# A change to a kernel

A Trainium2 kernel in raw Bass. Each change is traced through the code before it is run; then its result is given, and at the end why.

## The inputs

From the reference program:

~~~python
kernel_name = 'mk_seq_preln_d1_jaxref_r8_46ca5b'
_drawn_inputs = setup_inputs
def setup_inputs(seed: int=0):
    np.random.seed(seed)
    _w = jnp.asarray
    def _L0_attn_setup():
        import jax, jax.numpy as jnp
        import numpy as np
        D_MODEL = 128
        N_HEADS = 16
        D_HIDDEN = 512
        BATCH = 2
        N_CTX = 256
        def _split_heads(t, n_heads):
            B, S, D = t.shape
            return t.reshape(B, S, n_heads, D // n_heads).transpose(0, 2, 1, 3)
        key = jax.random.key(seed)
        ks = jax.random.split(key, 4)
        scale = 0.02
        x = jax.random.normal(ks[0], (BATCH, N_CTX, D_MODEL), dtype=jnp.float32)
        Wk = jax.random.normal(ks[1], (D_MODEL, D_MODEL), dtype=jnp.float32) * scale
        bk = jnp.zeros((D_MODEL,), dtype=jnp.float32)
        Wv = jax.random.normal(ks[2], (D_MODEL, D_HIDDEN), dtype=jnp.float32) * scale
        bv = jnp.zeros((D_HIDDEN,), dtype=jnp.float32)
        Wf = jax.random.normal(ks[3], (D_HIDDEN, D_MODEL), dtype=jnp.float32) * scale
        bf = jnp.zeros((D_MODEL,), dtype=jnp.float32)
        return {'x': x, 'Wk': Wk, 'bk': bk, 'Wv': Wv, 'bv': bv, 'Wf': Wf, 'bf': bf}
    _L0_attn_in = _L0_attn_setup()
    def _L0_ffn_setup():
        import jax, jax.numpy as jnp
        import numpy as np
        B, N, DIM = (2, 256, 128)
        HEADS, DIM_HEAD, EXPERTS = (8, 64, 8)
        SCALE = DIM_HEAD ** (-0.5)
        key = jax.random.key(seed)
        ks = jax.random.split(key, 6)
        dim_inner = HEADS * DIM_HEAD
        return {'x': jax.random.normal(ks[0], (B, N, DIM), jnp.float32), 'w_q': jax.random.normal(ks[1], (DIM, dim_inner), jnp.float32) * 0.02, 'w_k': jax.random.normal(ks[2], (DIM, dim_inner), jnp.float32) * 0.02, 'w_gate': jax.random.normal(ks[3], (DIM, HEADS * EXPERTS), jnp.float32) * 0.02, 'value_experts': jax.random.normal(ks[4], (EXPERTS, HEADS, DIM, DIM_HEAD), jnp.float32) * 0.02, 'output_experts': jax.random.normal(ks[5], (EXPERTS, HEADS, DIM_HEAD, DIM), jnp.float32) * 0.02}
    _L0_ffn_in = _L0_ffn_setup()
    _d = {'L0_attn_x': _L0_attn_in['x'], 'L0_attn_Wk': _L0_attn_in['Wk'], 'L0_attn_bk': _L0_attn_in['bk'], 'L0_attn_Wv': _L0_attn_in['Wv'], 'L0_attn_bv': _L0_attn_in['bv'], 'L0_attn_Wf': _L0_attn_in['Wf'], 'L0_attn_bf': _L0_attn_in['bf'], 'L0_ffn_w_q': _L0_ffn_in['w_q'], 'L0_ffn_w_k': _L0_ffn_in['w_k'], 'L0_ffn_w_gate': _L0_ffn_in['w_gate'], 'L0_ffn_value_experts': _L0_ffn_in['value_experts'], 'L0_ffn_output_experts': _L0_ffn_in['output_experts']}
    _x0 = _d['L0_attn_x']
    _d['L0_attn_x'] = jax.random.normal(jax.random.fold_in(jax.random.key(seed), 1), (8, 512, 128), dtype=_x0.dtype)
    del _x0
    return _d
def setup_inputs(seed=0):
    import zlib
    import numpy as np
    out = dict(_drawn_inputs(seed))
    spreads = {'L0_attn_bk': (0.0, 0.8), 'L0_attn_bv': (0.0, 0.738), 'L0_attn_bf': (0.0, 0.1)}
    factors = {'L0_attn_Wk': 8.0,
     'L0_attn_Wv': 8.0,
     'L0_attn_Wf': 5.086,
     'L0_ffn_w_q': 8.0,
     'L0_ffn_w_k': 8.0,
     'L0_ffn_w_gate': 8.0,
     'L0_ffn_value_experts': 8.0,
     'L0_ffn_output_experts': 8.0}
    for name, (base, spread) in spreads.items():
        noise = np.random.default_rng([zlib.crc32(name.encode()), seed]).standard_normal(out[name].shape)
        drawn = base * np.exp(spread * noise) if base else spread * noise
        out[name] = jnp.asarray(drawn.astype(out[name].dtype))
    for name, factor in factors.items():
        out[name] = (out[name] * factor).astype(out[name].dtype)
    return out
~~~

## The kernel

This version passes the check below. Parts that the changes do not touch are left out, as marked.

~~~python
import concourse.bass as bass
from concourse import mybir
from contextlib import ExitStack
from dataclasses import dataclass
F32 = mybir.dt.float32
F32R = mybir.dt.float32r
BF16 = mybir.dt.bfloat16
U32 = mybir.dt.uint32
ALU = mybir.AluOpType
ACT = mybir.ActivationFunctionType
AX = mybir.AxisListType
B, S, D = 8, 512, 128
P = 128
T = S // P
E = 8
HEADS = {"A": 16, "F": 8}
DV = {"A": 32, "F": 64}
GROUPS = 4
HG = {k: HEADS[k] // GROUPS for k in "AF"}
SPLIT_AT = 2
STAGES = 3
TILES = (((3, 0),), ((1, 0), (0, 256)), ((2, 0),))
EXP_LN = "natural_log_exp_and_others"
UNITS = {k: GROUPS * STAGES * HG[k] for k in "AF"}
NST = GROUPS * STAGES
DH = D // HEADS["A"]
SLICES = T
PARTS = 3
STACK = PARTS * PARTS * DH
KROWS = 96
NEG, POS = -3.0e38, 3.0e38
JUNK = 3
GS = 7
STEPS = {"A": 4, "F": 3}
EPS = 1e-5
SCALE = 0.125
RESTACK = {"A": 2 * PARTS + 1, "F": 2}
SENDS = 12
WRITES = 2 * PARTS
MROWS = {"A": PARTS, "F": 2}
BANK = {("F", "xT", 0): 0, ("F", "gate", 0): 4, ("F", "gmT", 0): 4, ("A", "xT", 0): 0, ("A", "K", 0): 0,
# ... lines 42 to 46 left out
VALUES = [(2 * p + t, e) for p in range(T // 2) for e in range(E) for t in range(2)]
VALUES_AT = {p: range(*r) for p, r in enumerate(((0, 0), (0, 12), (12, 22), (22, T * E)))}
MAX_FROM, NEGATE_AT, TRANSPOSE_AT = 20, 27, 30
N_MAX = 2 * STAGES * HG["F"]
MAX_AT = {MAX_FROM + n: range(N_MAX * n // (T * E - MAX_FROM), N_MAX * (n + 1) // (T * E - MAX_FROM))
          for n in range(T * E - MAX_FROM)}
def choices(n):
    return sum(e > 0 for t, e in VALUES[:n])
TURN = E
def place(phases):
    at, u = {}, 0
    for phase, steps, first, units in phases:
        at.update({(phase, n): [] for n in range(steps)})
        for m in range(units):
            at[phase, first + m * (steps - first) // units].append(u)
            u += 1
    assert u == T * E - TURN
    return at
FIRST_AT = 12
FIRST = {FIRST_AT + n: (n,) for n in range(STAGES * HG["A"])}
OUTPUTS = place([("F", UNITS["F"], 14, 8), ("pre", STAGES * HG["A"], 0, 6), ("A", 3 * STAGES * HG["A"], 0, 10)])
PREP = {"stats": 24, "norm": 26, "xT": 28, "q0": 29, "q_rest": 30, "q1": 31, "q2": 32, "K": 32, "k0": 34, "k_rest": 35,
        "k1": 36, "k2": 37}
HOTS_AT = {("F", 1): 0, ("F", 4): 1, ("A", 0): 2, ("A", 4): 3}
# ... lines 71 to 74 left out
    def count(self, batch, n):
        return max(self.per * batch + n, 0)
def build(nc, x, wk, bk, wv, bv, wf, bf, wq, wkf, wg, ve, oe, ident, consts, out):
    ctx = ExitStack()
    with ctx:
        def sb(name, shape, dt=F32):
            return ctx.enter_context(nc.sbuf_tensor(name, shape, dt))
        def sem(name, per=1):
            return Tally(ctx.enter_context(nc.semaphore(name)), per)
# ... lines 84 to 90 left out
        wf_sb = sb("wf_sb", [P, GROUPS, D])
        hots = sb("hots", [P, 2, E, S], BF16)
        ident_sb = sb("ident_sb", [P, P])
        ident_b = sb("ident_b", [P, P], BF16)
# ... lines 95 to 108 left out
        val = sb("val", [P, T, S])
        osb = sb("osb", [P, GROUPS, S])
        pt = sb("pt", [P, 8, S])
        at = sb("at", [P, 2, S])
        y_sb = at[:, 1]
        gmt = sb("gmt", [64, S], BF16)
        masked = sb("masked", [P, JUNK, S])
# ... lines 116 to 126 left out
        zmax, zlow, zabs, lng = sb("zmax", [P, T * 8]), sb("zlow", [P, T * 8]), sb("zabs", [P, T * 8]), sb("lng", [P, T * 8])
        gflat = osb[:].rearrange("p a b -> p (a b)")
        g_s, g_w = gflat[:, 0:256], gflat[:, 256:512]
        hot = gflat[:, 768:1024].bitcast(U32)
        hot_b = gflat[:, 1024:1152].bitcast(BF16).rearrange("p (t c) -> p t c", c=64)
        ve_raw = oe_sb[:].rearrange("p (e c) d -> p e (c d)", e=E)
        hots_raw = hots[:].rearrange("p a e n -> p (a e n)").bitcast(F32)
        raw = {"wq": hots_raw[:, 0:512], "wkf": hots_raw[:, 512:1024], "wg": hots_raw[:, 1024:1088]}
        rest = xn["F"][:].rearrange("p t d -> p (t d)")
        osb3 = masked[:, 0]
        def part(n):
            return masked[:, n // 2, :].bitcast(BF16)[:, (n % 2) * S:(n % 2) * S + S]
        def by_head(ap):
            return ap.rearrange("p (a e) -> p a e", e=E)
        def bank(name):
            return ctx.enter_context(nc.psum_tensor(name, [P, S], F32))
# ... lines 143 to 146 left out
        parts_d = {n: nc.dram_tensor(f"parts_{n}", (PARTS, DH, HEADS["A"], S), BF16).ap() for n in "qk"}
        zeros_d = nc.dram_tensor("zeros_d", (4, 4096), F32).ap()
        ones_d = nc.dram_tensor("ones_d", (2, 4096), F32).ap()
        onesb_d = nc.dram_tensor("onesb_d", (PARTS, 8192), BF16).ap()
        v_d = nc.dram_tensor("v_d", (T, P, S), F32).ap()
        hot_d = nc.dram_tensor("hot_d", (64, S), BF16).ap()
# ... lines 153 to 157 left out
        def K2(name, a, f):
            return {"A": sem(name + "A", a), "F": sem(name + "F", f)}
# ... lines 160 to 186 left out
        moe1_ready, based, chosen, vf = (
            sem("moe1_ready", T * E), sem("based", T), sem("chosen", choices(T * E)), sem("vf", T))
        hot_out, at_done, at_used = sem("hot_out", 16), sem("at_done", T * E), sem("at_used", T * E)
        hots_in = [sem(f"hots_in{n}", 2 * 2 * 16) for n in range(2)]
        acc_copied, out_ready, y_done, y_out = (
            sem("acc_copied"), sem("out_ready"), sem("y_done"), sem("y_out", 16))
        block = ctx.enter_context(nc.Block())
        @block.sync
        def _(sp):
# ... lines 196 to 210 left out
            def parts_to_dram(a, name):
                first_part, ready = {"q": (0, (q1, q2, q3)), "k": (PARTS, (k1, k2, k3))}[name]
                for m in range(PARTS):
                    sp.wait_ge(ready[m].sem, ready[m].count(a, 1))
                    sp.dma_start(parts_d[name][m].rearrange("d h n -> h d n"), part(first_part + m)
                                 ).then_inc(parts_out.sem, 16)
# ... lines 217 to 252 left out
            def hots_to_dram(f):
                sp.wait_ge(gmt_done.sem, gmt_done.count(f, 1))
                if hots_in[1].count(f, 0):
                    sp.wait_ge(hots_in[1].sem, hots_in[1].count(f, 0))
                sp.dma_start(hot_d, gmt[:]).then_inc(hot_out.sem, 16)
            def layer_a(a):
# ... lines 259 to 273 left out
            def store(f):
                sp.wait_ge(y_done.sem, y_done.count(f, 1))
                sp.dma_start(out[f].rearrange("(t p) d -> p t d", p=P), y_sb.rearrange("p (t d) -> p t d", d=D)
                             ).then_inc(y_out.sem, 16)
# ... lines 278 to 310 left out
        def _(pe):
            mm = nc.tensor.matmul
            banks = [None] * 6
            def mm3(dst, lh, ll, rh, rl):
                mm(dst, lh, rh, start=True, stop=False)
                mm(dst, ll, rh, start=False, stop=False)
                return mm(dst, lh, rl, start=False, stop=True)
            def free(k, name, n, drained):
                i = BANK[(k, name, n)]
                if banks[i] is not None:
                    tally, *count = banks[i]
                    pe.wait_ge(tally.sem, tally.count(*count))
                banks[i] = drained
                return ps_m[i]
            def transposed(k, b):
                dst = free(k, "xT", 0, (xl_done[k], b, 1))
                for t in range(T):
                    pe.wait_ge(ln_xn[k].sem, ln_xn[k].count(b, t + 1))
                    last = nc.tensor.transpose(dst[:, t * P:t * P + P], xn[k][:, t, :], ident_sb[:])
                last.then_inc(xt_ready[k].sem, 1)
            def keys_a(a):
                pe.wait_ge(xl_done["A"].sem, xl_done["A"].count(a, 1))
                dst = free("A", "K", 0, (kf, a, 1))
                mm3(dst[:], wk_h[:], wk_l[:], xh[:], xl[:]).then_inc(k_ready.sem, 1)
            def values_a(a, ts):
                for t in ts:
                    dst = free("A", "V", t, (va, a, t + 1))
                    r = slice(t * P, t * P + P)
                    mm3(dst[:], xh[:, r], xl[:, r], wv_h[:], wv_l[:]).then_inc(v_ready.sem, 1)
# ... lines 340 to 372 left out
            def gates_transposed(f):
                dst = free("F", "gmT", 0, (gmt_done, f, 1))
                pe.wait_ge(gt_ready.sem, gt_ready.count(f, 1))
                for t in range(T):
                    last = nc.tensor.transpose(dst[:].bitcast(BF16)[0:64, t * P:t * P + P], hot_b[:, t, :], ident_b[:])
                last.then_inc(gt_made.sem, 1)
            def score(k, dst, h, rows, cols):
                (l1, l2), (r1, r2) = rows, cols
                if k == "A":
                    return mm(dst, l1[0:KROWS, h, l2], r1[0:KROWS, h, r2], start=True, stop=True)
                mm(dst, l1[0][:, h, l2], r1[0][:, h, r2], start=True, stop=False)
                return mm(dst, l1[1][0:KROWS, h, l2], r1[1][0:KROWS, h, r2], start=False, stop=True)
            Q = {"A": qs, "F": (s1q, s2q)}
            KK = {"A": ks, "F": (s1k, s2k)}
            def tile(n, m=1):
                return slice(n * P, (n + m) * P)
# ... lines 389 to 463 left out
            def product(f, u):
                if u == 0:
                    free("F", "acc", 0, (acc_copied, f, 1))
                pe.wait_ge(at_done.sem, at_done.count(f, u + 1))
                mm(ps_m[1][:], oe_sb[:, u], at[:, u % 2], start=u == 0, stop=u == T * E - 1).then_inc(at_used.sem, 1)
            def outputs(f, phase, n):
                for u in OUTPUTS[phase, n]:
                    if u >= 1:
                        product(f, u - 1)
            def outputs_end(f):
                dst = free("F", "out", 0, (y_done, f, 1))
                pe.wait_ge(acc_copied.sem, acc_copied.count(f, 1))
                for t in range(T):
                    last = nc.tensor.transpose(dst[:, t * P:t * P + P], at[:, 0, t * P:t * P + P], ident_sb[:])
                last.then_inc(out_ready.sem, 1)
            def attention_a(a):
                n_units = STAGES * HG["A"]
                for g in range(2):
                    if g == 0 and a > 0:
                        continue
                    pe.wait_ge(restacked_a[g].sem, restacked_a[g].count(a, 16 * RESTACK["A"]))
                    for n in range(n_units):
                        max_unit("A", a, g, n)
                        if a > 0:
                            outputs(a - 1, "pre", n)
                        if g == 1 and n == n_units // 2 - 1:
                            maxima_transposed("A", a, 0)
                for g in range(GROUPS):
                    if g + 2 < GROUPS:
                        pe.wait_ge(restacked_a[g + 2].sem, restacked_a[g + 2].count(a, 16 * RESTACK["A"]))
                    pe.wait_ge(mrow["A"][g % 2].sem, mrow["A"][g % 2].count(a, 16 * MROWS["A"] * (g // 2 + 1)))
                    for s in range(STAGES):
                        n = g * STAGES + s
                        for j in range(HG["A"]):
                            u = n * HG["A"] + j
                            score_unit("A", a, g, s, j)
                            if g + 2 < GROUPS:
                                max_unit("A", a, g + 2, s * HG["A"] + j)
                            if a > 0 and ("A", u) in OUTPUTS:
                                outputs(a - 1, "A", u)
                            if s == 1 and j == 0 and g + 1 < GROUPS:
                                maxima_transposed("A", a, g + 1)
                            if a + 1 < B and u == PREP["xT"]:
                                transposed("A", a + 1)
                            elif a + 1 < B and u == PREP["K"]:
                                keys_a(a + 1)
                        if n > 0:
                            weigh("A", a, n - 1)
                weigh("A", a, NST - 1)
            def attention_f(f):
                for g in range(GROUPS):
                    if g + 2 < GROUPS:
                        pe.wait_ge(pair_sent[g].sem, pair_sent[g].count(f, 2 * 16 * SENDS))
                    pe.wait_ge(mrow["F"][g % 2].sem, mrow["F"][g % 2].count(f, 16 * MROWS["F"] * (g // 2 + 1)))
                    for s in range(STAGES):
                        n = g * STAGES + s
                        for j in range(HG["F"]):
                            u = n * HG["F"] + j
                            score_unit("F", f, g, s, j)
                            if g + 2 < GROUPS:
                                max_unit("F", f, g + 2, s * HG["F"] + j)
                            outputs(f, "F", u)
                            if f + 1 < B:
                                if u == FIRST_AT:
                                    pe.wait_ge(restacked_a[0].sem, restacked_a[0].count(f + 1, 16 * RESTACK["A"]))
                                for m in FIRST.get(u, ()):
                                    max_unit("A", f + 1, 0, m)
                            if s == 1 and j == 0 and g + 1 < GROUPS:
                                maxima_transposed("F", f, g + 1)
                        if n == 1:
                            pe.wait_ge(vf.sem, vf.count(f, T))
                        if n > 0:
                            weigh("F", f, n - 1)
                weigh("F", f, NST - 1)
            def project_back(a, groups):
# ... lines 539 to 542 left out
                for g in groups:
                    for t in range(T):
                        if g == 0 and t == 0:
                            pe.wait_ge(gelu_done.sem, gelu_done.count(a, 1))
                        elif g == GROUPS - 1:
                            pe.wait_ge(gelu_done.sem, gelu_done.count(a, 2 + t))
                        o = osb3 if g == GROUPS - 1 else osb[:, g]
                        last = mm(dst[:, t * P:t * P + P], o[:, t * P:t * P + P], wf_sb[:, g],
                                  start=g == 0 and t == 0, stop=g == GROUPS - 1 and t == T - 1)
                if groups[-1] == GROUPS - 1:
                    last.then_inc(w_ready.sem, 1)
            def turn(a):
                f, first = a - 1, T * E - TURN
                if a + 1 < B:
                    pe.wait_ge(exp_done["A"].sem, exp_done["A"].count(a, UNITS["A"]))
                    values_a(a + 1, (0, 1))
                if f >= 0:
                    product(f, first - 1)
                    product(f, first)
                project_back(a, (0, 1, 2))
                if f >= 0:
                    product(f, first + 1)
                    product(f, first + 2)
                project_back(a, (3,))
                if a + 1 < B:
                    values_a(a + 1, (2, 3))
                if f >= 0:
                    for u in range(first + 3, T * E - 1):
                        product(f, u)
                transposed("F", a)
# ... lines 573 to 599 left out
        def _(act):
            copy = lambda dst, src: nc.scalar.activation(dst, src, ACT.Copy)
            def x_high(k, b):
                act.wait_ge(xt_ready[k].sem, xt_ready[k].count(b, 1))
                copy(xh[:], ps_m[BANK[(k, "xT", 0)]][:]).then_inc(xh_done[k].sem, 1)
            def q_part0(a):
                act.wait_ge(xt_ready["A"].sem, xt_ready["A"].count(a, 1))
                if a > 0:
                    if den_done["A"].count(a - 1, UNITS["A"]):
                        act.wait_ge(den_done["A"].sem, den_done["A"].count(a - 1, UNITS["A"]))
                copy(part(0), ps_m[BANK[("A", "xT", 0)]][:]).then_inc(q1.sem, 1)
                x_high("A", a)
            def q_part1(a):
                act.wait_ge(q_r.sem, q_r.count(a, 1))
                copy(part(1), rest).then_inc(q2.sem, 1)
            def k_part0(a):
                act.wait_ge(k_ready.sem, k_ready.count(a, 1))
                act.wait_ge(q3.sem, q3.count(a, 1))
                nc.scalar.activation(rest, ps_m[BANK[("A", "K", 0)]][:], ACT.Identity,
                                     bias=bk_sb[:, 0:1]).then_inc(kf.sem, 1)
                act.wait_ge(kf.sem, kf.count(a, 1))
                copy(part(3), rest).then_inc(k1.sem, 1)
            def k_part1(a):
                act.wait_ge(k_r.sem, k_r.count(a, 1))
                copy(part(4), rest).then_inc(k2.sem, 1)
            def values_a(a, ts):
                if a > 0:
                    if pv_done["A"].count(a - 1, NST):
                        act.wait_ge(pv_done["A"].sem, pv_done["A"].count(a - 1, NST))
                for t in ts:
                    act.wait_ge(v_ready.sem, v_ready.count(a, t + 1))
                    copy(val[:, t], ps_m[BANK[("A", "V", t)]][:]).then_inc(va.sem, 1)
# ... lines 632 to 640 left out
            def repeat_hots(f, p):
                if p == 0:
                    act.wait_ge(hot_out.sem, hot_out.count(f, 16))
                if at_done.count(f, max(p - 1, 0) * E):
                    act.wait_ge(at_done.sem, at_done.count(f, max(p - 1, 0) * E))
                for a in range(2):
                    row = hot_d[(2 * p + a) * E:(2 * p + a + 1) * E].rearrange("e n -> (e n)")
                    nc.scalar.dma_start(hots[64 * a:64 * a + 64, p % 2].rearrange("p e n -> p (e n)"),
                                        row.partition_broadcast(64)).then_inc(hots_in[p % 2].sem, 16)
            def sums(k, b, g):
                act.wait_ge(pv_done[k].sem, pv_done[k].count(b, (g + 1) * STAGES))
                if k == "A":
                    if at_done.count(b - 1, (g + 1) * E):
                        act.wait_ge(at_done.sem, at_done.count(b - 1, (g + 1) * E))
                    nc.scalar.activation(osb[:, g], ps_o[g % 2][:], ACT.Identity, bias=bv_sb[:, g:g + 1]
                                         ).then_inc(sums_out[k].sem, 1)
                else:
                    copy(osb[:, g], ps_o[g % 2][:]).then_inc(sums_out[k].sem, 1)
            def denominators(k, b, g, n):
                j, part_ = n // STAGES, n % STAGES
# ... lines 661 to 687 left out
            def attention(k, b):
                n_units = STAGES * HG[k]
                outs = b if k == "F" else b - 1
                for g in range(2):
                    if k == "F" or g == 1 or b == 0:
                        for n in range(n_units):
                            denominators(k, b, g, n)
                            if g == 1 and n == (4 if k == "F" else n_units // 2 - 1):
                                maxima(k, b, 0)
                        logs(k, b, g)
                if k == "F":
                    for sent in pair_sent:
                        act.wait_ge(sent.sem, sent.count(b, 2 * 16 * SENDS))
                for g in range(GROUPS):
                    if g == SPLIT_AT and k == "A" and b == 0:
                        expert_weights_high()
                    for s in range(STAGES):
                        n = g * STAGES + s
                        if outs >= 0 and (k, n) in HOTS_AT:
                            repeat_hots(outs, HOTS_AT[k, n])
                        if n >= 2:
                            act.wait_ge(pv_done[k].sem, pv_done[k].count(b, n - 1))
                        elif k == "A":
                            if pv_done["F"].count(b, 0):
                                act.wait_ge(pv_done["F"].sem, pv_done["F"].count(b, 0))
                        else:
                            act.wait_ge(pv_done["A"].sem, pv_done["A"].count(b, NST))
                        for j in range(HG[k]):
                            u, m = n * HG[k] + j, s * HG[k] + j
                            act.wait_ge(s_ready[k].sem, s_ready[k].count(b, u + 1))
                            c0, c1 = ((0, S), (0, 384), (P, S))[s]
                            nc.scalar.activation(pt[:, (n % 2) * 4 + j, 0:c1 - c0], ps_exp[u % 2][:, c0:c1],
                                                 ACT.Exp).then_inc(exp_done[k].sem, 1)
                            if m > 0 and g + 2 < GROUPS:
                                denominators(k, b, g + 2, m - 1)
                            elif m == 0 and 1 <= g and g + 1 < GROUPS:
                                denominators(k, b, g + 1, n_units - 1)
                                logs(k, b, g + 1)
                            if k == "F" and b + 1 < B:
                                for first in FIRST.get(u - 1, ()):
                                    denominators("A", b + 1, 0, first)
                            if s == 1 and j == 0 and g + 1 < GROUPS:
                                maxima(k, b, g + 1)
                            if k == "A" and b + 1 < B:
                                prepare(b + 1, u)
                        if s == 0 and g > 0:
                            sums(k, b, g - 1)
                if k == "F":
                    sums(k, b, GROUPS - 1)
                    if b + 1 < B:
                        for first in FIRST[NST * HG[k] - 1]:
                            denominators("A", b + 1, 0, first)
                        logs("A", b + 1, 0)
            def turn(a):
                g = GROUPS - 1
                act.wait_ge(sums_out["A"].sem, sums_out["A"].count(a, g))
                nc.scalar.activation(osb[:, 0:g], osb[:, 0:g], ACT.Gelu).then_inc(gelu_done.sem, 1)
                if a + 1 < B:
                    values_a(a + 1, (0, 1))
                act.wait_ge(pv_done["A"].sem, pv_done["A"].count(a, NST))
                if a + 1 < B:
                    act.wait_ge(parts_out.sem, parts_out.count(a + 1, 16 * WRITES))
                for t in range(T):
                    c = slice(t * P, (t + 1) * P)
                    nc.scalar.activation(osb3[:, c], ps_o[g % 2][:, c], ACT.Gelu, bias=bv_sb[:, g:g + 1]
                                         ).then_inc(gelu_done.sem, 1)
                nc.scalar.preload_act_table_set(EXP_LN)
                if a + 1 < B:
                    values_a(a + 1, (2, 3))
                x_high("F", a)
                if a > 0:
                    outputs_end(a - 1)
            def experts(f):
                act.wait_ge(gate_ready.sem, gate_ready.count(f, 1))
                nc.scalar.activation(g_s, ps_m[BANK[("F", "gate", 0)]][:, 0:256], ACT.Exp, scale=-1.0
                                     ).then_inc(gate_exp.sem, 1)
                for u in range(8):
                    act.wait_ge(qk_ready.sem, qk_ready.count(f, u + 1))
                    if u % 2 == 0 and u >= 4:
                        act.wait_ge(pair_sent[u // 2 % 2].sem, pair_sent[u // 2 % 2].count(f, 16 * SENDS))
                    nc.scalar.activation(pt[:, 4 * (u // 2 % 2) + 2 * (u % 2)].bitcast(F32R),
                                         ps_m[BANK[("F", "qk", u)]][:], ACT.Copy,
                                         scale=(SCALE, 1.0)[u % 2]).then_inc(qk_hi.sem, 1)
                    if u % 2 == 1:
                        for n in VALUES_AT[u // 2]:
                            t, e = VALUES[n]
                            if e == 0:
                                act.wait_ge(moe1_ready.sem, moe1_ready.count(f, n + 1))
                                if f + 1 < B:
                                    act.wait_ge(v_out[t].sem, v_out[t].count(f, 16))
                                copy(val[:, t], ps_m[BANK[("F", "moe1", n)]][:]).then_inc(based.sem, 1)
                    if u == 3:
                        act.wait_ge(gt_made.sem, gt_made.count(f, 1))
                        if hot_out.count(f, 0):
                            act.wait_ge(hot_out.sem, hot_out.count(f, 0))
                        copy(gmt[:], ps_m[BANK[("F", "gmT", 0)]][:].bitcast(BF16)[0:64, 0:S]).then_inc(gmt_done.sem, 1)
                        act.wait_ge(zabs_made.sem, zabs_made.count(f, 1))
                        nc.scalar.activation(zabs[:], zabs[:], ACT.Exp, scale=-1.0).then_inc(soft_made.sem, 1)
                        act.wait_ge(soft_made.sem, soft_made.count(f, 1))
                        nc.scalar.activation(zabs[:], zabs[:], ACT.Ln, bias=1.0).then_inc(soft_made.sem, 1)
            def outputs_end(f):
                act.wait_ge(at_used.sem, at_used.count(f, T * E))
                copy(at[:, 0], ps_m[BANK[("F", "acc", 0)]][:]).then_inc(acc_copied.sem, 1)
            def expert_weights_high():
                act.wait_ge(w_in[2].sem, w_in[2].count(0, 16 * 4))
                for dst, name in ((wq_h, "wq"), (wkf_h, "wkf"), (wg_h, "wg")):
                    copy(dst[:], raw[name]).then_inc(split_hi.sem, 1)
                copy(ve_h[:], ve_raw).then_inc(split_hi.sem, 1)
            nc.scalar.preload_act_table_set(EXP_LN)
            act.wait_ge(w_in[0].sem, w_in[0].count(0, 16 * 4))
            copy(wk_h[:], gflat[:, 0:128]).then_inc(split_hi.sem, 1)
            copy(wv_h[:], gflat[:, 128:640]).then_inc(split_hi.sem, 1)
            q_part0(0)
            q_part1(0)
            k_part0(0)
            k_part1(0)
            act.wait_ge(split_lo.sem, split_lo.count(0, 2))
            values_a(0, range(T))
            act.wait_ge(w_in[1].sem, w_in[1].count(0, 16 * 3))
            for b in range(B):
                attention("A", b)
                turn(b)
                experts(b)
                attention("F", b)
            repeat_hots(B - 1, 2)
            repeat_hots(B - 1, 3)
            outputs_end(B - 1)
        @block.gpsimd
        def _(pool):
            tt = nc.gpsimd.tensor_tensor
            def inverse_deviation(k, b):
                pool.wait_ge(ln_ve[k].sem, ln_ve[k].count(b, 1))
                tt(rstd[:], veps[:], half[:], ALU.pow).then_inc(ln_rs[k].sem, 1)
            def residual(a):
                pool.wait_ge(ln_xn["A"].sem, ln_xn["A"].count(a, T))
                if y_done.count(a - 1, 0):
                    pool.wait_ge(y_done.sem, y_done.count(a - 1, 0))
                r = x1[a % 2]
                tt(r[:], x_sb[:], xn["A"][:], ALU.add).then_inc(resid.sem, 1)
                pool.wait_ge(resid.sem, resid.count(a, 1))
                tt(r[:], r[:], bf_sb[:].unsqueeze(1).to_broadcast([P, T, D]), ALU.add).then_inc(resid.sem, 1)
            def attention(k, b):
                for n in range(NST):
                    if k == "A" and b + 1 < B and n * HG["A"] == PREP["stats"]:
                        inverse_deviation("A", b + 1)
                    pool.wait_ge(exp_done[k].sem, exp_done[k].count(b, (n + 1) * HG[k]))
                    s0, m = (n % 2) * 4, 2 if n % STAGES == 2 else 1
                    v = pt[:, s0:s0 + HG[k], 0:m * P].rearrange("p h (m c) -> p h m c", c=P)
                    nc.gpsimd.affine_select(out=v, in_=v, compare_op=ALU.is_ge, fill=0.0, base=0,
                                            pattern=[[0, HG[k]], [0, m], [1, P]], channel_multiplier=-1
                                            ).then_inc(causal[k].sem, 1)
            def gated_values(f):
                for t in range(T):
                    pool.wait_ge(chosen.sem, chosen.count(f, choices((t // 2 + 1) * 2 * E)))
                    v = val[:, t].rearrange("p (h k) -> p h k", k=64)
                    tt(v, v, gmax[:, t * 8:t * 8 + 8].unsqueeze(2).to_broadcast([P, 8, 64]), ALU.mult
                       ).then_inc(vf.sem, 1)
            def last_outputs(f, units):
                for u in units:
                    if u == T * E - TURN:
                        pool.wait_ge(at_done.sem, at_done.count(f, u))
                        pool.wait_ge(hots_in[1].sem, hots_in[1].count(f, 2 * 2 * 16))
                    pool.wait_ge(at_used.sem, at_used.count(f, u - 1))
                    tt(at[:, u % 2], osb[:, u // E], hots[:, u // E % 2, u % E], ALU.mult).then_inc(at_done.sem, 1)
            nc.gpsimd.memset(half[:], -0.5).then_inc(set_p.sem, 1)
            pool.wait_ge(set_p.sem, set_p.count(0, 1))
            inverse_deviation("A", 0)
            nc.gpsimd.memset(s2q[:].bitcast(F32), 0.0).then_inc(set_p.sem, 1)
            nc.gpsimd.memset(s2k[:].bitcast(F32), 0.0).then_inc(set_p.sem, 1)
            pool.wait_ge(set_v.sem, set_v.count(0, 2))
            nc.gpsimd.affine_select(out=mask[:, S - P:S], in_=mask[:, S - P:S], compare_op=ALU.is_ge, fill=NEG,
                                    base=0, pattern=[[-1, P]], channel_multiplier=1).then_inc(set_p.sem, 1)
            pool.wait_ge(w_in[1].sem, w_in[1].count(0, 16 * 3))
            residual(0)
            first = T * E - TURN
            for b in range(B):
                attention("A", b)
                if b > 0:
                    last_outputs(b - 1, range(first, first + 3))
                inverse_deviation("F", b)
                if b > 0:
                    last_outputs(b - 1, range(first + 3, T * E))
                gated_values(b)
                attention("F", b)
                if b + 1 < B:
                    residual(b + 1)
        @block.vector
        def _(dve):
            v = nc.vector
            def statistics(k, b, src):
                for t in range(T):
                    v.bn_stats(st[:, t, :], src[:, t, :]).then_inc(ln_st[k].sem, 1)
                for t in range(T):
                    dve.wait_ge(ln_st[k].sem, ln_st[k].count(b, t + 1))
                    v.bn_aggr(mv[:, t, :], st[:, t, :]).then_inc(ln_mv[k].sem, 1)
                dve.wait_ge(ln_mv[k].sem, ln_mv[k].count(b, T))
                v.tensor_scalar(veps[:], mv[:, :, 1], EPS, None, ALU.add).then_inc(ln_ve[k].sem, 1)
            def normalise(k, b, src):
                dve.wait_ge(ln_rs[k].sem, ln_rs[k].count(b, 1))
                for t in range(T):
                    v.tensor_scalar(xn[k][:, t, :], src[:, t, :], mv[:, t, 0:1], rstd[:, t:t + 1],
                                    ALU.subtract, ALU.mult).then_inc(ln_xn[k].sem, 1)
            def x_low(k, b):
                dve.wait_ge(xh_done[k].sem, xh_done[k].count(b, 1))
                v.tensor_tensor(xl[:], ps_m[BANK[(k, "xT", 0)]][:], xh[:].bitcast(F32), ALU.subtract
                                ).then_inc(xl_done[k].sem, 1)
            def q_rest(a):
                dve.wait_ge(q1.sem, q1.count(a, 1))
                dve.wait_ge(xh_done["A"].sem, xh_done["A"].count(a, 1))
                v.tensor_tensor(rest, ps_m[BANK[("A", "xT", 0)]][:], part(0), ALU.subtract).then_inc(q_r.sem, 1)
                x_low("A", a)
            def q_part2(a):
                dve.wait_ge(q2.sem, q2.count(a, 1))
                v.tensor_tensor(part(2), rest, part(1), ALU.subtract).then_inc(q3.sem, 1)
            def k_rest(a):
                dve.wait_ge(k1.sem, k1.count(a, 1))
                v.tensor_tensor(rest, rest, part(3), ALU.subtract).then_inc(k_r.sem, 1)
            def k_part2(a):
                dve.wait_ge(k2.sem, k2.count(a, 1))
                v.tensor_tensor(part(5), rest, part(4), ALU.subtract).then_inc(k3.sem, 1)
            def prepare(a, u):
                if u == PREP["stats"]:
                    dve.wait_ge(x_in.sem, x_in.count(a, 16))
                    statistics("A", a, x_sb)
                elif u == PREP["norm"]:
                    if resid.count(a - 1, 2):
                        dve.wait_ge(resid.sem, resid.count(a - 1, 2))
                    normalise("A", a, x_sb)
                elif u == PREP["q_rest"]:
                    q_rest(a)
                elif u == PREP["q2"]:
                    q_part2(a)
                elif u == PREP["k_rest"]:
                    k_rest(a)
                elif u == PREP["k2"]:
                    k_part2(a)
            def max_unit(k, b, g, n):
                j, part_ = n // STAGES, n % STAGES
                u = g * STAGES * HG[k] + n
                if u >= JUNK:
                    dve.wait_ge(den_done[k].sem, den_done[k].count(b, u - JUNK + 1))
                elif k == "F":
                    dve.wait_ge(w_ready.sem, w_ready.count(b, 1))
                    if b + 1 < B:
                        dve.wait_ge(parts_out.sem, parts_out.count(b + 1, 16 * WRITES))
                elif b > 0:
                    if den_done["F"].count(b, 0):
                        dve.wait_ge(den_done["F"].sem, den_done["F"].count(b, 0))
                else:
                    dve.wait_ge(parts_out.sem, parts_out.count(0, 16 * WRITES))
                dve.wait_ge(max_ready[k].sem, max_ready[k].count(b, u + 1))
                src = ps_max[u % 2]
                for t, c0 in TILES[part_]:
                    w = (t + 1) * P
                    last = v.tensor_tensor_reduce(out=masked[:, u % JUNK, c0:c0 + w], in0=src[:, c0:c0 + w],
                                                  in1=mask[:, S - w:S], scale=-1.0, scalar=POS, op0=ALU.add, op1=ALU.min,
                                                  accum_out=low[:, g % 2, 4 * j + t:4 * j + t + 1])
                last.then_inc(max_done[k].sem, 1)
            def negate(k, b, g):
                c = 4 * HG[k]
                r = nm_r[:, g % 2, 0:c]
                dve.wait_ge(max_done[k].sem, max_done[k].count(b, (g + 1) * STAGES * HG[k]))
                dve.wait_ge(ln_done[k].sem, ln_done[k].count(b, g + 1))
                if t_ready[k].count(b, g - 1):
                    dve.wait_ge(t_ready[k].sem, t_ready[k].count(b, g - 1))
                v.tensor_tensor(r, low[:, g % 2, 0:c], lnd[:, g % 2, 0:c], ALU.subtract).then_inc(neg_step[k].sem, 1)
                done = STEPS[k] * g + 1
                dve.wait_ge(neg_step[k].sem, neg_step[k].count(b, done))
                if k == "A":
                    a = [nm_a[:, g % 2, 16 * n:16 * n + 16] for n in range(PARTS)]
                    v.tensor_copy(a[0], r).then_inc(neg_step[k].sem, 1)
                    dve.wait_ge(neg_step[k].sem, neg_step[k].count(b, done + 1))
                    v.tensor_tensor(r, r, a[0], ALU.subtract).then_inc(neg_step[k].sem, 1)
                    dve.wait_ge(neg_step[k].sem, neg_step[k].count(b, done + 2))
                    v.tensor_copy(a[1], r).then_inc(neg_step[k].sem, 1)
                    dve.wait_ge(neg_step[k].sem, neg_step[k].count(b, done + 3))
                    v.tensor_tensor(a[2], r, a[1], ALU.subtract).then_inc(neg_ready[k].sem, 1)
                else:
                    a = [nm_f[:, g % 2, 8 * n:8 * n + 8] for n in range(2)]
                    dve.wait_ge(lng_made.sem, lng_made.count(b, 1))
                    v.tensor_tensor(r, r, lng[:, c * g:c * g + c], ALU.add).then_inc(neg_step[k].sem, 1)
                    dve.wait_ge(neg_step[k].sem, neg_step[k].count(b, done + 1))
                    v.tensor_copy(a[0].bitcast(F32R), r).then_inc(neg_step[k].sem, 1)
                    dve.wait_ge(neg_step[k].sem, neg_step[k].count(b, done + 2))
                    v.tensor_tensor(a[1].bitcast(F32R), r, a[0], ALU.subtract).then_inc(neg_ready[k].sem, 1)
            def choose(f, u):
                if u >= 2:
                    dve.wait_ge(at_used.sem, at_used.count(f, u - 1))
                else:
                    if y_out.count(f, 0):
                        dve.wait_ge(y_out.sem, y_out.count(f, 0))
                if u % E == 0:
                    p = u // E
                    dve.wait_ge(hots_in[p % 2].sem, hots_in[p % 2].count(f, 2 * 16 * (p // 2 + 1)))
                    dve.wait_ge(sums_out["F"].sem, sums_out["F"].count(f, p + 1))
                v.tensor_tensor(at[:, u % 2], osb[:, u // E], hots[:, u // E % 2, u % E], ALU.mult
                                ).then_inc(at_done.sem, 1)
            def outputs(f, phase, n):
                for u in OUTPUTS[phase, n]:
                    choose(f, u)
            def outputs_end(f):
                dve.wait_ge(out_ready.sem, out_ready.count(f, 1))
                v.tensor_tensor(y_sb, ps_m[BANK[("F", "out", 0)]][:],
                                x1[f % 2][:].rearrange("p t d -> p (t d)"), ALU.add).then_inc(y_done.sem, 1)
            def attention_a(a):
                n_units = STAGES * HG["A"]
                if a > 0:
                    negate("A", a, 0)
                for g in range(2):
                    if g == 0 and a > 0:
                        continue
                    for n in range(n_units):
                        max_unit("A", a, g, n)
                        if a > 0:
                            outputs(a - 1, "pre", n)
                        elif g == 1 and n == 2:
                            negate("A", 0, 0)
                for g in range(GROUPS):
                    if g == SPLIT_AT and a == 0:
                        expert_weights_low()
                    for s in range(STAGES):
                        for j in range(HG["A"]):
                            u, m = (g * STAGES + s) * HG["A"] + j, s * HG["A"] + j
                            if g + 2 < GROUPS:
                                max_unit("A", a, g + 2, m)
                            if a > 0 and ("A", u) in OUTPUTS:
                                outputs(a - 1, "A", u)
                            if m == 1 and g + 1 < GROUPS:
                                negate("A", a, g + 1)
                            if a + 1 < B:
                                prepare(a + 1, u)
            def attention_f(f):
                for g in range(GROUPS):
                    for s in range(STAGES):
                        for j in range(HG["F"]):
                            u, m = (g * STAGES + s) * HG["F"] + j, s * HG["F"] + j
                            if g + 2 < GROUPS:
                                max_unit("F", f, g + 2, m)
                            outputs(f, "F", u)
                            if f + 1 < B:
                                for first in FIRST.get(u, ()):
                                    max_unit("A", f + 1, 0, first)
                            if m == 1 and g + 1 < GROUPS:
                                negate("F", f, g + 1)
            def gate_ops(f):
                def step(n, ins):
                    ins.then_inc(gate_step.sem, 1)
                def after(n):
                    dve.wait_ge(gate_step.sem, gate_step.count(f, n))
                dve.wait_ge(gate_exp.sem, gate_exp.count(f, 1))
                dve.wait_ge(gate_ready.sem, gate_ready.count(f, 1))
                v.tensor_reduce(zmax[:], by_head(ps_m[BANK[("F", "gate", 0)]][:, 0:256]), AX.X, ALU.max
                                ).then_inc(gate_exp.sem, 1)
                step(1, v.tensor_scalar(g_w, g_s, 1.0, None, ALU.add))
                yield
                after(1)
                step(2, v.reciprocal(g_s, g_w))
                yield
                after(2)
                step(3, v.tensor_reduce(gmax[:], by_head(g_s), AX.X, ALU.max))
                yield
                after(3)
                step(4, v.tensor_tensor(by_head(g_w), by_head(g_s), gmax[:].unsqueeze(2).to_broadcast([P, T * 8, E]),
                                        ALU.is_ge))
                yield
                after(4)
                step(5, v.tensor_tensor(by_head(g_w), by_head(g_w), rank[:].unsqueeze(1).to_broadcast([P, T * 8, E]),
                                        ALU.mult))
                yield
                after(5)
                step(6, v.tensor_reduce(wmax[:], by_head(g_w), AX.X, ALU.max))
                yield
                after(6)
                step(7, v.tensor_tensor(by_head(hot), by_head(g_w), wmax[:].unsqueeze(2).to_broadcast([P, T * 8, E]),
                                        ALU.is_equal))
                yield
                after(7)
                v.tensor_copy(hot_b, hot.rearrange("p (t c) -> p t c", c=64)).then_inc(gt_ready.sem, 1)
                yield
            def log_gates(f):
                dve.wait_ge(gate_exp.sem, gate_exp.count(f, 2))
                v.tensor_scalar(zlow[:], zmax[:], 0.0, None, ALU.min).then_inc(low_gate.sem, 1)
                dve.wait_ge(low_gate.sem, low_gate.count(f, 1))
                v.scalar_tensor_tensor(out=zabs[:], in0=zlow[:], scalar=-2.0, in1=zmax[:], op0=ALU.mult,
                                       op1=ALU.add).then_inc(zabs_made.sem, 1)
            def log_gates_end(f):
                dve.wait_ge(soft_made.sem, soft_made.count(f, 2))
                v.tensor_tensor(lng[:].rearrange("p (h t) -> p h t", t=T),
                                zlow[:].rearrange("p (t h) -> p h t", t=T),
                                zabs[:].rearrange("p (t h) -> p h t", t=T), ALU.subtract).then_inc(lng_made.sem, 1)
            def experts(f):
                dve.wait_ge(x1_done.sem, x1_done.count(f, 1))
                statistics("F", f, x1[f % 2])
                normalise("F", f, x1[f % 2])
                x_low("F", f)
                gates = gate_ops(f)
                for u in range(8):
                    dve.wait_ge(qk_hi.sem, qk_hi.count(f, u + 1))
                    hi = pt[:, 4 * (u // 2 % 2) + 2 * (u % 2)]
                    lo = pt[:, 4 * (u // 2 % 2) + 2 * (u % 2) + 1]
                    v.scalar_tensor_tensor(out=lo.bitcast(F32R), in0=ps_m[BANK[("F", "qk", u)]][:],
                                           scalar=(SCALE, 1.0)[u % 2], in1=hi, op0=ALU.mult, op1=ALU.subtract
                                           ).then_inc(qk_lo.sem, 1)
                    if u == 0 and f > 0:
                        outputs_end(f - 1)
                    if u < 4:
                        next(gates)
                        next(gates)
                    if u == 0:
                        log_gates(f)
                    elif u == 5:
                        log_gates_end(f)
                    if u % 2 == 1:
                        expert_values(f, u // 2)
            def expert_values(f, pair):
                for n in VALUES_AT[pair]:
                    t, e = VALUES[n]
                    if e > 0:
                        dve.wait_ge(moe1_ready.sem, moe1_ready.count(f, n + 1))
                        if e == 1:
                            dve.wait_ge(based.sem, based.count(f, t + 1))
                        else:
                            dve.wait_ge(chosen.sem, chosen.count(f, choices(n - 1)))
                        pick = by_head(hot[:, t * 64:t * 64 + 64])[:, :, e:e + 1].to_broadcast([P, 8, 64])
                        v.copy_predicated(val[:, t].rearrange("p (h k) -> p h k", k=64), pick,
                                          ps_m[BANK[("F", "moe1", n)]][:].rearrange("p (h k) -> p h k", k=64)
                                          ).then_inc(chosen.sem, 1)
                    for u in MAX_AT.get(n, ()):
                        g, m = divmod(u, STAGES * HG["F"])
                        max_unit("F", f, g, m)
                    if n == NEGATE_AT:
                        negate("F", f, 0)
            def first_layer(a):
                dve.wait_ge(w_ready.sem, w_ready.count(a, 1))
                dve.wait_ge(resid.sem, resid.count(a, 2))
                r = x1[a % 2][:].rearrange("p t d -> p (t d)")
                v.tensor_tensor(r, ps_m[BANK[("A", "W", 0)]][:], r, ALU.add).then_inc(x1_done.sem, 1)
            def low_half(n, hi, lo, raw):
                dve.wait_ge(split_hi.sem, split_hi.count(0, n + 1))
                v.tensor_tensor(lo[:], raw, hi[:].bitcast(F32), ALU.subtract).then_inc(split_lo.sem, 1)
            def expert_weights_low():
                dve.wait_ge(w_in[2].sem, w_in[2].count(0, 16 * 4))
                for n, (hi, lo, name) in enumerate(((wq_h, wq_l, "wq"), (wkf_h, wkf_l, "wkf"), (wg_h, wg_l, "wg"))):
                    low_half(2 + n, hi, lo, raw[name])
                low_half(5, ve_h, ve_l, ve_raw)
            v.memset(nm_f[:], 0.0).then_inc(set_v.sem, 1)
            v.memset(mask[:], 0.0).then_inc(set_v.sem, 1)
            for e in range(E):
                v.memset(rank[:, e:e + 1], float(E - e))
            v.memset(s1q[:].bitcast(F32), 0.0).then_inc(set_v.sem, 1)
            dve.wait_ge(x_in.sem, x_in.count(0, 16))
            statistics("A", 0, x_sb)
            normalise("A", 0, x_sb)
            dve.wait_ge(w_in[0].sem, w_in[0].count(0, 16 * 4))
            v.tensor_copy(ident_b[:], ident_sb[:]).then_inc(set_v.sem, 1)
            low_half(0, wk_h, wk_l, gflat[:, 0:128])
            low_half(1, wv_h, wv_l, gflat[:, 128:640])
            q_rest(0)
            q_part2(0)
            k_rest(0)
            k_part2(0)
            for b in range(B):
                attention_a(b)
                first_layer(b)
                experts(b)
                attention_f(b)
            for u in range(E, T * E):
                choose(B - 1, u)
            outputs_end(B - 1)
_NAMES = ["x", "wk", "bk", "wv", "bv", "wf", "bf", "wq", "wkf", "wg", "ve", "oe", "ident", "consts"]
def kernel(L0_attn_x, L0_attn_Wk, L0_attn_bk, L0_attn_Wv, L0_attn_bv, L0_attn_Wf, L0_attn_bf,
           L0_ffn_w_q, L0_ffn_w_k, L0_ffn_w_gate, L0_ffn_value_experts, L0_ffn_output_experts):
    import numpy as np
    import concourse.bacc as bacc
    from concourse.bass_utils import run_bass_kernel_spmd
    ve = np.transpose(np.asarray(L0_ffn_value_experts), (2, 0, 1, 3)).reshape(P, E * S)
    oe = np.asarray(L0_ffn_output_experts).reshape(E, 4, P, D).transpose(2, 1, 0, 3).reshape(P, 4 * E * D)
    bv = np.asarray(L0_attn_bv).reshape(GROUPS, P).T
    wf = np.asarray(L0_attn_Wf).reshape(GROUPS, P, D).transpose(1, 0, 2).reshape(P, GROUPS * D)
    consts = np.ones((9, 4096), np.float32)
    consts[5:9] = 0.0
    consts[2:5] = np.full((3, 4096), 0x3F803F80, np.uint32).view(np.float32)
    values = [L0_attn_x, L0_attn_Wk, L0_attn_bk, L0_attn_Wv, bv, wf, L0_attn_bf, L0_ffn_w_q,
              L0_ffn_w_k, L0_ffn_w_gate, ve, oe, np.eye(P, dtype=np.float32), consts]
    nc = bacc.Bacc("TRN2", target_bir_lowering=False, num_devices=1)
    arrays, args = {}, []
    for name, a in zip(_NAMES, values):
        a = np.ascontiguousarray(a)
        arrays[f"in_{name}"] = a
        args.append(nc.dram_tensor(f"in_{name}", a.shape, mybir.dt.from_np(a.dtype), kind="ExternalInput").ap())
    out = nc.dram_tensor("out_0", (B, S, D), F32, kind="ExternalOutput").ap()
    build(nc, *args, out)
    r = run_bass_kernel_spmd(nc, [arrays], core_ids=[0])
    return r.results[0]["out_0"]
~~~

## The check

Each version is built for the chip and then run in the instruction-level simulator with its race detector on. The run must end, and the outputs must be finite and agree with the reference within bounds. A version can fail by a data race, a semaphore race, a deadlock, NaN or inf, wrong values, a read of memory that it has not written, or a refusal by the build. The simulator fills memory that was never written with NaN and refuses most reads of bytes that still belong to an earlier tile. The race detector takes semaphore waits and drains, with what follows from them, as order. Queue order serves between TensorE's matmuls and transposes, except in the row-tile case below; on another engine it does not order a compute instruction's write after an earlier compute instruction's read, whatever the distance. It also counts as data races, when nothing orders them, two engines on one PSUM bank and 32-partition quadrant, reads included; two matmuls from different row tiles of one tiling mode into one bank and quadrant; and two Pool instructions in which different Q7 cores both read or both write the same 16 partitions, the cores being counted from each operand's start partition. A wait on an engine's compute instruction covers its earlier compute instructions. Most reads of SBUF or PSUM bytes last written under another tensor's name are refused, padding included.

## Change 1, to the kernel above

~~~diff
--- before.py
+++ after.py
@@ -842,13 +842,6 @@
                     v = val[:, t].rearrange("p (h k) -> p h k", k=64)
                     tt(v, v, gmax[:, t * 8:t * 8 + 8].unsqueeze(2).to_broadcast([P, 8, 64]), ALU.mult
                        ).then_inc(vf.sem, 1)
-            def last_outputs(f, units):
-                for u in units:
-                    if u == T * E - TURN:
-                        pool.wait_ge(at_done.sem, at_done.count(f, u))
-                        pool.wait_ge(hots_in[1].sem, hots_in[1].count(f, 2 * 2 * 16))
-                    pool.wait_ge(at_used.sem, at_used.count(f, u - 1))
-                    tt(at[:, u % 2], osb[:, u // E], hots[:, u // E % 2, u % E], ALU.mult).then_inc(at_done.sem, 1)
             nc.gpsimd.memset(half[:], -0.5).then_inc(set_p.sem, 1)
             pool.wait_ge(set_p.sem, set_p.count(0, 1))
             inverse_deviation("A", 0)
@@ -859,14 +852,9 @@
                                     base=0, pattern=[[-1, P]], channel_multiplier=1).then_inc(set_p.sem, 1)
             pool.wait_ge(w_in[1].sem, w_in[1].count(0, 16 * 3))
             residual(0)
-            first = T * E - TURN
             for b in range(B):
                 attention("A", b)
-                if b > 0:
-                    last_outputs(b - 1, range(first, first + 3))
                 inverse_deviation("F", b)
-                if b > 0:
-                    last_outputs(b - 1, range(first + 3, T * E))
                 gated_values(b)
                 attention("F", b)
                 if b + 1 < B:
@@ -1079,7 +1067,13 @@
                 dve.wait_ge(x1_done.sem, x1_done.count(f, 1))
                 statistics("F", f, x1[f % 2])
                 normalise("F", f, x1[f % 2])
+                if f > 0:
+                    for u in range(T * E - TURN + 3, T * E - 1):
+                        choose(f - 1, u)
                 x_low("F", f)
+                if f > 0:
+                    for u in range(T * E - 1, T * E):
+                        choose(f - 1, u)
                 gates = gate_ops(f)
                 for u in range(8):
                     dve.wait_ge(qk_hi.sem, qk_hi.count(f, u + 1))
@@ -1146,8 +1140,12 @@
             q_part2(0)
             k_rest(0)
             k_part2(0)
+            first = T * E - TURN
             for b in range(B):
                 attention_a(b)
+                if b > 0:
+                    for u in range(first, first + 3):
+                        choose(b - 1, u)
                 first_layer(b)
                 experts(b)
                 attention_f(b)
~~~

### Trace

1. The hunks, in order.
   - Pool: `last_outputs` goes. It held waits on `at_done`, `hots_in[1]` and `at_used`, and wrote `at[:, u % 2]` from `osb` and `hots`.
   - Pool loop: its two calls go (units 24..26, then 27..31), along with `first`.
   - Vector `experts`: units 27..30 of `choose(f - 1, u)` come after `normalise`, and unit 31 after `x_low`.
   - Vector loop: `first = 24`, and units 24..26 of batch b-1 come between `attention_a(b)` and `first_layer(b)`.

2. Unit coverage. TURN = 8 and T*E = 32. `OUTPUTS` places 8+6+10 = 24 units, 0..23. The new ranges are `range(24, 27)`, `range(27, 31)` and `range(31, 32)`, so each unit is issued once and in order. For b = 0 nothing is issued. For b = 1..7 they serve batches 0..6. Batch 7 keeps its tail `for u in range(E, T * E)`. So `at_done` still gains 32 per batch.

3. Which waits left with the Pool block, and does `choose` have them?
   - `at_done.count(f, 24)`: it ordered Pool after Vector's own unit 23. All increments now come from Vector, and the WAR on `at` is carried by `at_used`.
   - `hots_in[1].count(f, 64)`: at u = 24, p = 3, `choose` waits `hots_in[1]` for 2*16*(3//2+1) = 64, the same number.
   - `at_used.count(f, u - 1)`: `choose` has it for u >= 2.
   - `choose` also waits `sums_out["F"].count(f, 4)` at u = 24, and that covers ScalarE's write of `osb[:, 3]`. ScalarE issued this before it began attention A of the next batch, so it can be met.

4. Can the `hots_in[1]` wait be met by the wrong increments? Per batch it receives p = 1 (32) and p = 3 (32). The p = 3 DMAs are issued after `at_done` reaches count(f, 16). Unit 8 had already waited for 32 in full by then. Count 64 is therefore the whole of both pairs, which agrees with the Trainium skill's page on DMA, where only the full increment shows that the data landed. The next batch's p = 1 waits for `at_done.count(f+1, 0)`, i.e. all 32 units of f, including the last read of `hots[:, 1]`.

5. Does Vector now block before something PE needs? Take b = 1, f = 0. Unit 24 needs `at_used` >= 23, i.e. products 0..22. `outputs` on PE runs product(u-1) for u up to 23, so product 22 is issued within attention. The `hots` copies are issued at ("A", 4), inside ScalarE's attention, once `at_done` is 16. Unit 15 is placed before the late A units: the eight F and six pre units give 0..13, and the A phase has 144 steps with units 14.. at steps 0, 14, and so on. Unit 16 falls at step 28, but it needs p = 2, issued at ("A", 0) and requiring only at_done 8. The p = 3 copies at n = 4 (step 16) need unit 15, which is at step 14. These were passing relations and Vector reaches unit 24 only after them.

6. Unit 25 needs `at_used` 24, product 23. On PE in `turn(1)` this stands after `exp_done["A"]` and `values_a(a + 1, (0, 1))`. ScalarE's exps and Pool's masks need nothing from Vector beyond `attention_a`. The `free` waits in `values_a` name drains of work already sent; the BANK table is partly left out, but no Vector drain between unit 24 and unit 25 was there before to be delayed except `x1_done` of this batch, whose matmuls (`project_back`) are not yet issued. Product 23 needs `at_done` 24, made by unit 23. Unit 26 needs product 24, which needs unit 24. Closed.

7. `first_layer(1)` waits `w_ready`. PE reaches it through products 25 and 26, needing `at_done` 26 and 27. Units 25 and 26 are already issued before `first_layer`. This would have been the cycle had only two units been moved ahead; three suffice. The ScalarE side waits `parts_out.count(a + 1, ...)`, fed by Vector's `k_part2` at u = 37 of `attention_a`, earlier.

8. Units 27..30 come after `normalise("F", 1)`, which waits `ln_rs["F"]` from Pool. Pool now goes from attention A straight to `inverse_deviation`, needing only `ln_ve`. Next, unit 27 needs product 25 and unit 28 needs product 26, both issued before `w_ready`. Unit 29 needs product 27, after `values_a(a + 1, (2, 3))`. If its bank was W's, the drain is `x1_done`, already issued; if V 0/1's, ScalarE copied it earlier in its turn. Unit 30 needs product 28. PE's products 27..30 need `at_done` 28..31, ending with unit 30.

9. Does placing unit 31 after `x_low` close a loop? `x_low` waits `xh_done["F"]`, ScalarE waits `xt_ready["F"]`, and PE's `transposed("F", a)` follows product 30, which needs unit 30, issued before `x_low`. ScalarE calls `x_high("F", a)` before `outputs_end(a - 1)`, so its wait for `at_used` 32 comes after the transpose is served. Product 31 is in left-out lines, but it cannot be before `transposed`, because the printed range stops at 30. Unit 31 itself waits only for product 29. No cycle arises.

10. Data hazards on `at`. Unit 31 writes `at[:, 1]` after product 29 has read it. Vector's `outputs_end(f-1)` writes `y_sb = at[:, 1]` after `out_ready`, which follows `acc_copied`, which follows `at_used` 32. ScalarE's copy into `at[:, 0]` follows the same count. Next batch's unit 0 waits `y_out.count(f, 0)`, which follows the transposes of `at[:, 0]`.

11. Hazards on `osb[:, 3]`. The A Gelu writes `osb[:, 0:3]`, the last A group goes to `osb3 = masked[:, 0]`, and the gate scratch spans gflat 0:512, 768:1024 and 1024:1152, all below 1536. Only `sums("F", b, 3)` writes it again; `outputs_end` on ScalarE waited for `at_used` 32 long before, and that covers Vector's read of it.

12. Does Pool's later work lose an order? `gated_values` waits `chosen`, a Vector count, before touching `val` and `gmax`. `affine_select` waits `exp_done`. `residual(b+1)` waits `ln_xn` and `y_done.count(b, 0)`, which covers the last read of the same `x1` buffer. `inverse_deviation` writes `rstd` after `ln_ve`, a later Vector instruction than the previous `normalise`. None leaned on `at_used`.

13. Legality: `choose` is the existing Vector product over SBUF operands starting at partition 0, with F32 and BF16 inputs. No PSUM operand or storage is added. `first` as a loop name in `attention_f` is local there.

14. Weighing: no fault follows. The riskiest access is unit 31's write after `x_low`; it is closed by `dve.wait_ge(at_used.sem, at_used.count(f, u - 1))` and by unit 30 preceding `x_low`. The left-out tail of PE's `turn` is the remaining uncertainty. The forecast is a pass.

Verdict before the run: it passes the check (chance of passing: 92 in 100).

### Result

The version passed the check. It also gave the right result on a Trainium2 chip.

## Why change 1 passed

A near version deadlocked:

~~~text
DeadlockException: Deadlock detected!
simulate(): machine quiescent with 33 timeline(s) still parked — deadlock:
  core 0 I-12383: parked on SemWait { wait: SyncWait { sync_type: semaphore, id: 201, ant_name: Some("chosen"), wait_mode: sem_ge_imm, wait_value: Some(42), wait_reg: None }, receive_overhead_ns: 35 }
  core 0 I-13703: parked on SemWait { wait: SyncWait { sync_type: semaphore, id: 123, ant_name: Some("xh_doneF"), wait_mode: sem_ge_imm, wait_value: Some(2), wait_reg: None }, receive_overhead_ns: 7 }
[cut]
~~~

From that version to this one:

~~~diff
--- before.py
+++ after.py
@@ -1069,9 +1069,9 @@
                 normalise("F", f, x1[f % 2])
                 if f > 0:
-                    for u in range(T * E - TURN + 3, T * E - 2):
+                    for u in range(T * E - TURN + 3, T * E - 1):
                         choose(f - 1, u)
                 x_low("F", f)
                 if f > 0:
-                    for u in range(T * E - 2, T * E):
+                    for u in range(T * E - 1, T * E):
                         choose(f - 1, u)
                 gates = gate_ops(f)
~~~

The tightest place is between the vector engine's `x_low("F", f)` and PE's `turn`. `x_low` waits for `xh_done`. The scalar engine gives that only after `xt_ready`, and PE gives that in `transposed("F", a)`, which stands after `for u in range(first + 3, T * E - 1): product(f, u)`, products 27 to 30. Product 30 waits for `at_done` 31, so unit 30 must be issued before `x_low`. `range(T * E - TURN + 3, T * E - 1)` does this. Unit 31 may follow, because `turn` stops at product 30 before the transpose and unit 31 itself needs only product 29.

The near version ended that range at `T * E - 2`, leaving unit 30 behind `x_low`. Unit 30 then waited for `x_low`, which waited for the transpose, which waited for product 30, which waited for unit 30. The message shows the vector side: `xh_doneF` at 2 is `count(1, 1)`, the first batch with earlier units. `chosen` at 42 is 28 + 14, which is `gated_values(1)` on Pool, a follower. PE's park is cut from the message, so its place is likely, not shown. The deciding rule comes from the code: an engine issues in program order, so a wait must not stand ahead of the work that meets it.

The trace in hindsight. The forecast was right. Steps 8 and 9 decided it: unit 30 precedes `x_low`, and product 31 comes later. Step 5 is false in its placement. It says "the A phase has 144 steps with units 14.. at steps 0, 14"; the call passes 3 * 3 * 4 = 36 steps, and `m * 36 // 10` gives 0, 3, 7 and so on to 32. So "Unit 16 falls at step 28" should be 7, and unit 15, "at step 14", is at 3. Its conclusion stands, since unit 15 still precedes the copies at `n = 4`, step 16. The cycle that step 7 names for only two units moved ahead was not run. The pass settles the doubt over the left-out tail of PE's `turn` and the banks.

To carry over. When units of a product chain move between engines, find for each wait on the new engine which product the other engine must issue first, and check that the unit feeding it is already ahead of that wait. Test the split point one unit to either side.
